# Rescheduling of the attention weighting, maxima negation, layer norm and expert feed-forward steps, with a tidier constant set-up

A Trainium2 kernel in raw Bass, reviewed for correctness before it was run.

## The reference

~~~python
import numpy as np
import jax
import jax.numpy as jnp
def _softmax(x, axis=-1):
    return jax.nn.softmax(x, axis=axis)
def _gelu(x):
    return jax.nn.gelu(x, approximate=True)
def _silu(x):
    return jax.nn.silu(x)
def _sigmoid(x):
    return jax.nn.sigmoid(x)
def _layernorm(x, axis=-1, eps=1e-05):
    m = jnp.mean(x, axis=axis, keepdims=True)
    v = jnp.var(x, axis=axis, keepdims=True)
    return (x - m) / jnp.sqrt(v + eps)
def _scatter_add(tgt, idx, src, axis=0):
    return tgt.at[idx].add(src)
def _segment_sum(src, seg, n):
    return jax.ops.segment_sum(src, seg, n)
kernel_name = 'mk_seq_postln_d1_jaxref_r4_981e43'
def setup_inputs(seed: int=0):
    np.random.seed(seed)
    _w = jnp.asarray
    def _L0_attn_setup():
        import jax, jax.numpy as jnp
        import numpy as np
        import math
        N_HEAD = 16
        def _causal_attn(q, k, v):
            d_k = q.shape[-1]
            s = jnp.einsum('bhqd,bhkd->bhqk', q, k) / math.sqrt(d_k)
            L, S = (q.shape[-2], k.shape[-2])
            mask = jnp.tril(jnp.ones((L, S), dtype=bool))
            s = jnp.where(mask, s, -jnp.inf)
            a = jax.nn.softmax(s, axis=-1)
            return jnp.einsum('bhqk,bhkd->bhqd', a, v)
        key = jax.random.key(seed)
        ks = jax.random.split(key, 8)
        B, T, C = (2, 512, 256)
        scale = 0.02
        return {'x': jax.random.normal(ks[0], (B, T, C), dtype=jnp.float32), 'W_attn': jax.random.normal(ks[1], (C, 2 * C), dtype=jnp.float32) * scale, 'b_attn': jnp.zeros((2 * C,), dtype=jnp.float32), 'W_k2': jax.random.normal(ks[2], (C, C), dtype=jnp.float32) * scale, 'b_k2': jnp.zeros((C,), dtype=jnp.float32), 'W_proj': jax.random.normal(ks[3], (C, C), dtype=jnp.float32) * scale, 'b_proj': jnp.zeros((C,), dtype=jnp.float32)}
    _L0_attn_in = _L0_attn_setup()
    def _L0_ffn_setup():
        import jax, jax.numpy as jnp
        import numpy as np
        NUM_EXPERTS = 8
        HIDDEN = 256
        INTER = 256
        BATCH = 2
        SEQ = 256
        TOP_K = 2
        SWIGLU_ALPHA = 1.702
        LIMIT = 7.0
        def _grouped_mm(x, w, expert_ids):
            onehot = jax.nn.one_hot(expert_ids, w.shape[0], dtype=x.dtype)
            y_all = jnp.einsum('tk,ekn->etn', x, w)
            return jnp.einsum('te,etn->tn', onehot, y_all)
        def _gpt_oss_swiglu(x):
            gate = jnp.minimum(x[..., ::2], LIMIT)
            up = jnp.clip(x[..., 1::2], -LIMIT, LIMIT)
            glu = gate * jax.nn.sigmoid(gate * SWIGLU_ALPHA)
            return (up + 1.0) * glu
        key = jax.random.key(seed)
        ks = jax.random.split(key, 7)
        hidden_states = jax.random.normal(ks[0], (BATCH, SEQ, HIDDEN), jnp.float32)
        router_indices = jax.random.randint(ks[1], (BATCH * SEQ, TOP_K), 0, NUM_EXPERTS)
        routing_weights = jax.nn.softmax(jax.random.normal(ks[2], (BATCH * SEQ, NUM_EXPERTS), jnp.float32), axis=-1)
        scale = 0.02
        gate_up_proj = jax.random.normal(ks[3], (NUM_EXPERTS, HIDDEN, 2 * INTER), jnp.float32) * scale
        gate_up_proj_bias = jax.random.normal(ks[4], (NUM_EXPERTS, 2 * INTER), jnp.float32) * scale
        down_proj = jax.random.normal(ks[5], (NUM_EXPERTS, INTER, HIDDEN), jnp.float32) * scale
        down_proj_bias = jax.random.normal(ks[6], (NUM_EXPERTS, HIDDEN), jnp.float32) * scale
        return {'hidden_states': hidden_states, 'router_indices': router_indices, 'routing_weights': routing_weights, 'gate_up_proj': gate_up_proj, 'gate_up_proj_bias': gate_up_proj_bias, 'down_proj': down_proj, 'down_proj_bias': down_proj_bias}
    _L0_ffn_in = _L0_ffn_setup()
    _d = {'L0_attn_x': _L0_attn_in['x'], 'L0_attn_W_attn': _L0_attn_in['W_attn'], 'L0_attn_b_attn': _L0_attn_in['b_attn'], 'L0_attn_W_k2': _L0_attn_in['W_k2'], 'L0_attn_b_k2': _L0_attn_in['b_k2'], 'L0_attn_W_proj': _L0_attn_in['W_proj'], 'L0_attn_b_proj': _L0_attn_in['b_proj'], 'L0_ffn_router_indices': _L0_ffn_in['router_indices'], 'L0_ffn_routing_weights': _L0_ffn_in['routing_weights'], 'L0_ffn_gate_up_proj': _L0_ffn_in['gate_up_proj'], 'L0_ffn_gate_up_proj_bias': _L0_ffn_in['gate_up_proj_bias'], 'L0_ffn_down_proj': _L0_ffn_in['down_proj'], 'L0_ffn_down_proj_bias': _L0_ffn_in['down_proj_bias']}
    _x0 = _d['L0_attn_x']
    _d['L0_attn_x'] = jax.random.normal(jax.random.fold_in(jax.random.key(seed), 1), (32, 512, 256), dtype=_x0.dtype)
    del _x0
    return _d
def reference(L0_attn_x, L0_attn_W_attn, L0_attn_b_attn, L0_attn_W_k2, L0_attn_b_k2, L0_attn_W_proj, L0_attn_b_proj, L0_ffn_router_indices, L0_ffn_routing_weights, L0_ffn_gate_up_proj, L0_ffn_gate_up_proj_bias, L0_ffn_down_proj, L0_ffn_down_proj_bias):
    def _L0_attn_ref(x, W_attn, b_attn, W_k2, b_k2, W_proj, b_proj):
        import jax, jax.numpy as jnp
        import numpy as np
        import math
        N_HEAD = 16
        def _causal_attn(q, k, v):
            d_k = q.shape[-1]
            s = jnp.einsum('bhqd,bhkd->bhqk', q, k) / math.sqrt(d_k)
            L, S = (q.shape[-2], k.shape[-2])
            mask = jnp.tril(jnp.ones((L, S), dtype=bool))
            s = jnp.where(mask, s, -jnp.inf)
            a = jax.nn.softmax(s, axis=-1)
            return jnp.einsum('bhqk,bhkd->bhqd', a, v)
        B, T, C = x.shape
        H = N_HEAD
        d = C // H
        qk = x @ W_attn + b_attn
        q, k = (qk[..., :C], qk[..., C:])
        q = q.reshape(B, T, H, d).transpose(0, 2, 1, 3)
        k = k.reshape(B, T, H, d).transpose(0, 2, 1, 3)
        v = x.reshape(B, T, H, d).transpose(0, 2, 1, 3)
        y = _causal_attn(q, k, v)
        e = v[:, :, 1:, :] - y[:, :, :-1, :]
        k2 = (x[:, :-1] @ W_k2 + b_k2).reshape(B, T - 1, H, d).transpose(0, 2, 1, 3)
        q2 = q[:, :, 1:, :]
        y2 = _causal_attn(q2, k2, e)
        y2 = jnp.concatenate([jnp.zeros_like(y2[:, :, :1, :]), y2], axis=2)
        def proj(t):
            return t.transpose(0, 2, 1, 3).reshape(B, T, C) @ W_proj + b_proj
        return proj(y) + proj(y2)
    def _L0_ffn_ref(hidden_states, router_indices, routing_weights, gate_up_proj, gate_up_proj_bias, down_proj, down_proj_bias):
        import jax, jax.numpy as jnp
        import numpy as np
        NUM_EXPERTS = 8
        HIDDEN = 256
        INTER = 256
        BATCH = 2
        SEQ = 256
        TOP_K = 2
        SWIGLU_ALPHA = 1.702
        LIMIT = 7.0
        def _grouped_mm(x, w, expert_ids):
            onehot = jax.nn.one_hot(expert_ids, w.shape[0], dtype=x.dtype)
            y_all = jnp.einsum('tk,ekn->etn', x, w)
            return jnp.einsum('te,etn->tn', onehot, y_all)
        def _gpt_oss_swiglu(x):
            gate = jnp.minimum(x[..., ::2], LIMIT)
            up = jnp.clip(x[..., 1::2], -LIMIT, LIMIT)
            glu = gate * jax.nn.sigmoid(gate * SWIGLU_ALPHA)
            return (up + 1.0) * glu
        B = hidden_states.shape[0]
        H = hidden_states.shape[-1]
        x = hidden_states.reshape(-1, H)
        M = x.shape[0]
        top_k = router_indices.shape[1]
        num_experts = gate_up_proj.shape[0]
        topk_weights = jnp.take_along_axis(routing_weights, router_indices, axis=1)
        flat_experts = router_indices.reshape(-1)
        sort_idx = jnp.argsort(flat_experts)
        sorted_pos = sort_idx // top_k
        expert_sorted = flat_experts[sort_idx]
        grouped = x[sorted_pos]
        gate_up = _grouped_mm(grouped, gate_up_proj, expert_sorted)
        gate_up = gate_up + gate_up_proj_bias[expert_sorted]
        inter = _gpt_oss_swiglu(gate_up)
        down = _grouped_mm(inter, down_proj, expert_sorted)
        down = down + down_proj_bias[expert_sorted]
        down = down * topk_weights.reshape(-1)[sort_idx][:, None]
        out = jnp.zeros((M, H), x.dtype).at[sorted_pos].add(down)
        return out.reshape(B, -1, H)
    x = L0_attn_x
    x = _layernorm(x + _L0_attn_ref(x, L0_attn_W_attn, L0_attn_b_attn, L0_attn_W_k2, L0_attn_b_k2, L0_attn_W_proj, L0_attn_b_proj), axis=-1)
    x = _layernorm(x + _L0_ffn_ref(x, L0_ffn_router_indices, L0_ffn_routing_weights, L0_ffn_gate_up_proj, L0_ffn_gate_up_proj_bias, L0_ffn_down_proj, L0_ffn_down_proj_bias), axis=-1)
    return x
_drawn_inputs = setup_inputs
def setup_inputs(seed=0):
    import zlib
    import numpy as np
    out = dict(_drawn_inputs(seed))
    spreads = {'L0_attn_b_attn': (0.0, 0.8), 'L0_attn_b_k2': (0.0, 2.0), 'L0_attn_b_proj': (0.0, 0.1)}
    factors = {'L0_attn_W_attn': 8.0,
     'L0_attn_W_k2': 8.0,
     'L0_ffn_routing_weights': 8.0,
     'L0_ffn_gate_up_proj': 8.0,
     'L0_ffn_gate_up_proj_bias': 29.498,
     'L0_ffn_down_proj': 8.0,
     'L0_ffn_down_proj_bias': 200.0}
    for name, (base, spread) in spreads.items():
        noise = np.random.default_rng([zlib.crc32(name.encode()), seed]).standard_normal(out[name].shape)
        drawn = base * np.exp(spread * noise) if base else spread * noise
        out[name] = jnp.asarray(drawn.astype(out[name].dtype))
    for name, factor in factors.items():
        out[name] = (out[name] * factor).astype(out[name].dtype)
    return out
~~~

## The kernel before

This version passed the check below.

Parts that the change does not touch are left out, as marked.

~~~python
from contextlib import ExitStack
import numpy as np
import concourse.bass as bass
from concourse import mybir
F32 = mybir.dt.float32
BF16 = mybir.dt.bfloat16
I32 = mybir.dt.int32
ALU = mybir.AluOpType
ACT = mybir.ActivationFunctionType
P = 128
HEADS, HEAD_DIM = 16, 16
GROUP = 4
GROUPS = HEADS // GROUP
UNITS = 2 * GROUPS
SLOTS = 10
LEAD = 5
PARTS_Q = (0, 0, 1, 0, 2, 1)
PARTS_K = (0, 1, 0, 2, 0, 1)
TERMS = len(PARTS_Q)
SCORE_ROWS = TERMS * HEAD_DIM
MAX_PARTS = 3
MASKED = -1e30
LN_EPS = 1e-5
HUGE = 3e38
TWO_ONES = np.array([0x3F803F80], np.uint32).view(np.float32).item()
SWIGLU_ALPHA, LIMIT = 1.702, 7.0
KEY_BANKS = [[(h, 0, 0)] for h in range(4)] + [[(h, 3, 0), (h, 1, 128)] for h in range(4)] + [
    [(0, 2, 0), (1, 2, 256)], [(2, 2, 0), (3, 2, 256)]]
BANK_OF = {(h, kb): (n, col) for n, parts in enumerate(KEY_BANKS) for h, kb, col in parts}
MAX_BANKS = [[(h, 3, 0)] for h in range(4)] + [[(h, 2, 0), (h, 0, 384)] for h in range(4)] + [
    [(0, 1, 0), (1, 1, 256)], [(2, 1, 0), (3, 1, 256)]]
TRIANGLES = [(512, 2, 1), (512, 2, 1), (512, 2, 2), (512, 2, 2), (256, 4, 1)]
WEIGH_0A, WEIGH_0B = 6, 8
WEIGH_1 = 10
WEIGH_3, WEIGH_2 = 1, 2
COPY_AFTER = 1
FINISH = 5
REST_AFTER, LOW_AFTER = 1, 5
NEG_LOW_AFTER = 3
PIECES = {(7, 8): ('k', 0),
          (0, 8): ('q', 0),
          (1, 8): ('k', 1),
          (2, 8): ('q', 1),
          (4, 8): ('k2', 0),
          (5, 8): ('k2', 1)}
TRANSPOSE_X = ((7, 2), (7, 5))
NEGATE_FIRST, NEGATE_SECOND = 7, 3
NEXT_BATCH = (5, 3)
LOAD_RESID, ADD_BIAS = (1, 0), (1, 7)
TRANSPOSE_Y = ((1, 2), (1, 5))
PROJECT_OUT = ((2, 2), (2, 3), (3, 2), (3, 3))
LAYER_NORMS = (3, 5)
FFN_SLOTS = (1, 3, 4, 6, 7, 8, 9)
class Signal:
    def __init__(self, semaphore):
        self.semaphore, self.count = semaphore, 0
class Queue:
    def __init__(self):
        self.steps, self.waited = [], {}
    def add(self, make, waits=(), signal=None, by=1):
        fresh = []
        for point in waits:
            if point is None:
                continue
            sig, value = point
            if self.waited.get(id(sig), 0) < value:
                self.waited[id(sig)] = value
                fresh.append((sig.semaphore, value))
        self.steps.append((make, fresh, signal.semaphore if signal else None, by))
        if signal:
            signal.count += by
            return signal, signal.count
# ... lines 73 to 80 left out
def build_layer(nc, x, w_attn, b_attn, w_k2, b_k2, w_proj, b_proj,
                router_indices, routing_weights, w_up, b_up, w_down, b_down, out):
    batches, tokens, width = x.shape
    blocks = tokens // P
    halves = width // P
    heads_half = HEADS // halves
    experts, _, inter2 = w_up.shape
    inter = inter2 // 2
    routed = router_indices.shape[0]
    assert (tokens, width) == (512, 256) and routed == tokens and inter == width and batches > 1
    end_of_units = UNITS * batches
    n_rows = experts * inter2 // P
    ctx = ExitStack()
    with ctx:
        def sb(name, shape, dt=F32):
            return ctx.enter_context(nc.sbuf_tensor(name, shape, dt))
        def ps(name, cols):
            return ctx.enter_context(nc.psum_tensor(name, [P, cols], F32))
        def signal(name):
            return Signal(ctx.enter_context(nc.semaphore(name)))
        ident = sb("ident", [P, P])
        wq = sb("wq", [P, halves, 2 * halves, P])
        wk2 = sb("wk2", [P, halves, halves, P])
        wp = sb("wp", [P, halves, width])
        bias_qk = sb("bias_qk", [P, 3 * halves])
        bias2 = sb("bias2", [P, width])
        stack_q = [sb(f"stack_q{i}", [P, HEADS, tokens], BF16) for i in range(2)]
        stack_k = [sb(f"stack_k{i}", [P, HEADS, tokens], BF16) for i in range(2)]
        stack_k2 = [sb(f"stack_k2{i}", [P, HEADS, tokens], BF16) for i in range(2)]
        RING = 6
        KEY_DEPTH, MAX_DEPTH = 2, 3
        prob = [sb(f"prob{i}", [P, 1024]) for i in range(RING)]
        value1 = sb("value1", [P, blocks, HEADS, 32])
        value2 = sb("value2", [P, blocks, HEADS, 32])
        x_in = [sb(f"x_in{i}", [P, blocks, width]) for i in range(2)]
        x_next = sb("x_next", [P, blocks, width])
        resid = sb("resid", [P, blocks, width])
        y_sum = [sb(f"y_sum{i}", [P, blocks, width]) for i in range(2)]
        y_second = [sb(f"y_second{i}", [P, blocks, GROUP, HEAD_DIM]) for i in range(2)]
        y_t = sb("y_t", [P, halves, tokens])
        x_t = sb("x_t", [P, halves, tokens])
        heads_t = sb("heads_t", [P, tokens])
        part_h = [sb(f"part_h{i}", [P, tokens], BF16) for i in range(2)]
        part_m = [sb(f"part_m{i}", [P, tokens], BF16) for i in range(2)]
        part_l = [sb(f"part_l{i}", [P, tokens], BF16) for i in range(2)]
        part_r = [sb(f"part_r{i}", [P, tokens]) for i in range(2)]
        max_cols = [sb(f"max_cols{i}", [P, 2, HEADS, blocks]) for i in range(2)]
        neg_h = sb("neg_h", [64, P], BF16)
        neg_m = sb("neg_m", [64, P], BF16)
        neg_l = sb("neg_l", [64, P], BF16)
        neg_r = sb("neg_r", [64, P])
        mask_rows = [sb(f"mask_rows{i}", [P, tokens], BF16) for i in range(2)]
        mask_first = sb("mask_first", [P, P], BF16)
        JUNK = 2
        junk = [sb(f"junk{i}", [P, tokens], BF16) for i in range(JUNK)]
        den = sb("den", [P, blocks, GROUP])
        rden = sb("rden", [P, blocks, GROUP])
        stats = sb("stats", [P, blocks, 6])
        mean_var = sb("mean_var", [P, blocks, 2])
        var_eps = sb("var_eps", [P, blocks])
        log_var = sb("log_var", [P, blocks])
        rstd = sb("rstd", [P, 5, blocks])
        shift = sb("shift", [P, blocks])
        eps_col = sb("eps_col", [P, 1])
        x1_routed = sb("x1_routed", [P, blocks, width])
        score_t = [ps(f"score_t{i}", 512) for i in range(KEY_DEPTH)]
        score = [ps(f"score{i}", 512) for i in range(MAX_DEPTH)]
        out_t = ps("out_t", 512)
        misc = ps("misc", 512)
        turn = ps("turn", 512)
        s_loadw = signal("s_loadw")
        s_rows = signal("s_rows")
        s_const = signal("s_const")
        s_consta = signal("s_consta")
        s_x = [signal(f"s_x{i}") for i in range(2)]
        s_next = signal("s_next")
        s_resid_in = signal("s_resid_in")
        s_stack = {(kind, hf): signal(f"s_stack_{kind}{hf}") for kind in ("q", "k", "k2") for hf in range(halves)}
        s_maxrow = [signal(f"s_maxrow{i}") for i in range(2)]
        s_out = signal("s_out")
        s_score_t = signal("s_score_t")
        s_score = signal("s_score")
# ... lines 163 to 172 left out
        s_ffn_in = signal("s_ffn_in")
        pe, act, dve, pool, sp = (Queue() for _ in range(5))
        raw_attn = prob[0][:, :].rearrange("p (h n) -> p h n", h=halves)
        raw_k2 = prob[1][:, 0:halves * width].rearrange("p (h n) -> p h n", h=halves)
        raw_bias = prob[2][:, 0:width]
        sp.add(lambda e: e.dma_start(raw_attn, w_attn.rearrange("(h p) n -> p h n", p=P)), signal=s_loadw, by=16)
        sp.add(lambda e: e.dma_start(raw_k2, w_k2.rearrange("(h p) n -> p h n", p=P)), signal=s_loadw, by=16)
        sp.add(lambda e: e.dma_start(wp[:, :, :], w_proj.rearrange("(h p) n -> p h n", p=P)), signal=s_loadw, by=16)
        sp.add(lambda e: e.dma_start(raw_bias, b_proj.rearrange("(o n) -> o n", o=1).to_broadcast([P, width])),
               signal=s_loadw, by=16)
        bias_rows = prob[3][0:3 * halves, 0:P]
        bias_sorted = prob[3][0:3 * halves, P:2 * P]
        sp.add(lambda e: e.dma_start(prob[3][0:2 * halves, 0:P], b_attn.rearrange("(r p) -> r p", p=P)), signal=s_loadw, by=16)
        sp.add(lambda e: e.dma_start(prob[3][2 * halves:3 * halves, 0:P], b_k2.rearrange("(r p) -> r p", p=P)), signal=s_loadw, by=16)
        weights_loaded = (s_loadw, s_loadw.count)
        pool.add(lambda e: e.memset(ident[:, :], 1.0), signal=s_const)
        made = pool.add(lambda e: e.memset(x_next[:, :, :], 0.0), signal=s_const)
        next_zeroed = made
        pool.add(lambda e: e.memset(value1[:, :, :, :], 1.0), signal=s_const)
        pool.add(lambda e: e.memset(value2[:, :, :, :], 1.0), signal=s_const)
        for tile in (mask_rows[0], mask_rows[1], mask_first):
            pool.add(lambda e, tile=tile: e.memset(tile[:, :], 0.0), signal=s_const)
        made = pool.add(lambda e: e.memset(eps_col[:, :], LN_EPS), signal=s_const)
        pool.add(lambda e: e.affine_select(out=ident[:, :], in_=ident[:, :], compare_op=ALU.is_equal, fill=0.0,
                                           base=0, pattern=[[1, P]], channel_multiplier=-1),
                 waits=[made], signal=s_const)
        for a in range(2):
            tri = mask_rows[a][:, tokens - P:tokens]
            pool.add(lambda e, tri=tri, a=a: e.affine_select(
                out=tri, in_=tri, compare_op=ALU.is_ge, fill=MASKED, base=-a, pattern=[[-1, P]],
                channel_multiplier=1), signal=s_const)
        made = pool.add(lambda e: e.affine_select(
            out=mask_first[:, :], in_=mask_first[:, :], compare_op=ALU.is_ge, fill=MASKED, base=-1,
            pattern=[[-1, P]], channel_multiplier=1), signal=s_const)
        constants = made
        R = SCORE_ROWS
        def as_words(stack, rows):
            return stack[R:R + rows, :, :].rearrange("p h t -> p (h t)").bitcast(F32)
        made = dve.add(lambda e: e.memset(as_words(stack_k2[0], 2 * MAX_PARTS), TWO_ONES), signal=s_consta)
        first_rows = sp.add(lambda e: e.dma_start(stack_k[0][R:R + MAX_PARTS, :, :], stack_k2[0][R + MAX_PARTS:R + 2 * MAX_PARTS, :, :]),
               waits=[made], signal=s_rows, by=16)
        sp.add(lambda e: e.dma_start(stack_k[1][R:R + MAX_PARTS, :, :], stack_k2[0][R + MAX_PARTS:R + 2 * MAX_PARTS, :, :]),
               signal=s_rows, by=16)
        sp.add(lambda e: e.dma_start(stack_k2[1][R + MAX_PARTS:R + 2 * MAX_PARTS, :, :], stack_k2[0][R + MAX_PARTS:R + 2 * MAX_PARTS, :, :]),
               signal=s_rows, by=16)
        made = dve.add(lambda e: e.memset(as_words(stack_k2[0], MAX_PARTS), 0.0), waits=[made], signal=s_consta)
        rows_ready = sp.add(lambda e: e.dma_start(stack_k2[1][R:R + MAX_PARTS, :, :], stack_k2[0][R:R + MAX_PARTS, :, :]),
                            waits=[made], signal=s_rows, by=16)
        dve.add(lambda e: e.memset(mask_first[0:1, 0:1], 0.0), waits=[constants], signal=s_consta)
        for piece in range(2 * halves):
            made = dve.add(lambda e, piece=piece: e.tensor_copy(
                wq[:, :, piece, :].rearrange("p c (d h) -> p c d h", d=HEAD_DIM),
                raw_attn[:, :, piece * P:(piece + 1) * P].rearrange("p c (h d) -> p c d h", d=HEAD_DIM)),
                waits=[weights_loaded], signal=s_consta)
        for hf in range(halves):
            made = dve.add(lambda e, hf=hf: e.tensor_copy(
                wk2[:, :, hf, :].rearrange("p c (d h) -> p c d h", d=HEAD_DIM),
                raw_k2[:, :, hf * P:(hf + 1) * P].rearrange("p c (h d) -> p c d h", d=HEAD_DIM)),
# ... lines 231 to 245 left out
        exp_done, mask_done = {}, {}
        pair_read = {}
        bank_max = {}
        unit_pv_done = {}
# ... lines 250 to 256 left out
        piece_history = []
        later = {}
        def put_off(slots, steps):
            later.setdefault(state["now"] + slots, []).append(steps)
        def run_put_off(now):
            for steps in later.pop(now, []):
                steps()
# ... lines 264 to 360 left out
        def negate_maxima(b, a):
            src = max_cols[b % 2][:, a, :, :].rearrange("p h q -> p (h q)")
            n = HEADS * blocks
            done = pe.add(lambda e: e.transpose(turn[0:n, 0:P], src, ident[:, :]),
                          waits=[unit_max_done[UNITS * b + GROUPS * a + GROUPS - 1]] + state["turn_read"], signal=s_pe)
            high = act.add(lambda e: e.activation(neg_h[:, :], turn[0:n, 0:P], ACT.Copy, scale=-1.0),
                           waits=[done, state["neg_sent"]], signal=s_act)
# ... lines 368 to 374 left out
            def low_steps():
# ... lines 376 to 385 left out
                max_rows_ready[b, a] = state["neg_sent"] = sent
            put_off(1, rest_step)
            put_off(NEG_LOW_AFTER, low_steps)
        def key_bank(unit, n):
            b, a, g = unit_parts(unit)
            queries, keys, ready = stacks(unit)
            number = SLOTS * unit + n
            pair = number // 2
            bank = score_t[number % KEY_DEPTH]
            rows = SCORE_ROWS + MAX_PARTS * (a + 1)
            ready = ready + [max_rows_ready[b, 0], max_rows_ready[b, a], rows_ready]
            for h, kb, col in KEY_BANKS[n]:
                head, queries_n = GROUP * g + h, tokens - P * kb
                last = (h, kb, col) == KEY_BANKS[n][-1]
                done = pe.add(lambda e, head=head, kb=kb, col=col, queries_n=queries_n: e.matmul(
                    bank[:, col:col + queries_n], keys[0:rows, head, kb * P:(kb + 1) * P],
                    queries[0:rows, head, kb * P:tokens], start=True, stop=True),
                    waits=ready + [exp_done.get(number - KEY_DEPTH)], signal=s_score_t if last else None)
            unit_scores_done[unit] = done
            tile = prob[pair % RING]
            exp_done[number] = act.add(
                lambda e: e.activation(tile[:, n % 2 * 512:n % 2 * 512 + 512], bank[:, :], ACT.Exp,
                                       scale=1.0 / np.sqrt(HEAD_DIM).item()),
                waits=[done, pair_read.get(pair - RING), weights_ready], signal=s_exp)
            if n % 2 == 0:
                return
            step, runs, cut = TRIANGLES[n // 2]
            view = tile[:, :].rearrange("p (r s) -> p r s", s=step)[:, :, 0:cut * P]
            pattern = [[0, runs], [0, cut], [1, P]]
            mask_done[pair] = pool.add(lambda e: e.affine_select(
                out=view, in_=view, compare_op=ALU.is_ge, fill=0.0, base=-a, pattern=pattern,
                channel_multiplier=-1), waits=[exp_done[number]], signal=s_mask)
        def weigh(unit, kb, first, count, start=False, stop=False):
            b, a, g = unit_parts(unit)
            value = value2 if a else value1
            ready = value2_ready[b, g] if a else value1_ready[b]
            for h in range(GROUP):
                n, col = BANK_OF[h, kb]
                pair = (SLOTS * unit + n) // 2
                at = n % 2 * 512 + col + first - P * kb
                done = pe.add(lambda e, h=h, pair=pair, at=at: e.matmul(
                    out_t[32 * h:32 * h + 32, first:first + count], value[:, kb, GROUP * g + h, :],
                    prob[pair % RING][:, at:at + count], start=start, stop=stop, skip_group_check=True),
                    waits=[mask_done[pair], ready, heads_copied.get(unit - 1)],
                    signal=s_pv if h == GROUP - 1 else None)
            return done
        def weigh_slot(slot, unit):
            pair = SLOTS // 2 * unit
            if 0 <= unit < end_of_units:
                if slot == WEIGH_0A:
                    weigh(unit, 0, 0, 2 * P, start=True)
                if slot == WEIGH_0B:
                    pair_read[pair] = pair_read[pair + 1] = weigh(unit, 0, 2 * P, 2 * P)
                if slot == WEIGH_1:
                    weigh(unit, 1, P, 3 * P)
            before = unit - 1
            if not 0 <= before < end_of_units:
                return
            pair = SLOTS // 2 * before
            if slot == WEIGH_1 - SLOTS:
                weigh(before, 1, P, 3 * P)
            if slot == WEIGH_3:
                pair_read[pair + 2] = pair_read[pair + 3] = weigh(before, 3, 3 * P, P)
            if slot == WEIGH_2:
                pair_read[pair + 4] = unit_pv_done[before] = weigh(before, 2, 2 * P, 2 * P, stop=True)
                put_off(COPY_AFTER, lambda: copy_heads(before))
        def copy_heads(unit):
            heads_copied[unit] = act.add(lambda e: e.activation(heads_t[:, :], out_t[:, :], ACT.Copy),
                                         waits=[unit_pv_done[unit], state["heads_read"]], signal=s_act)
        def finish_unit(unit):
            b, a, g = unit_parts(unit)
            for t in range(blocks):
                done = pe.add(lambda e, t=t: e.transpose(turn[:, t * P:(t + 1) * P], heads_t[:, t * P:(t + 1) * P], ident[:, :]),
                              waits=[heads_copied[unit]] + state["turn_read"], signal=s_pe if t == blocks - 1 else None)
            state["heads_read"] = done
            heads = turn[:, :].rearrange("p (t h w) -> p t h w", t=blocks, h=GROUP)
            chans = slice(g * GROUP * HEAD_DIM, (g + 1) * GROUP * HEAD_DIM)
            y = y_sum[b % 2][:, :, chans].rearrange("p t (h d) -> p t h d", d=HEAD_DIM)
# ... lines 464 to 479 left out
            def add_up():
                if a:
                    y_added[b] = state["second", g % 2] = pool.add(
                        lambda e: e.tensor_tensor(y, y, second, ALU.add),
                        waits=[made["normal"], value2_ready[b, g]], signal=s_pool)
                    return
                nxt = x_next[:, :, chans].rearrange("p t (h d) -> p t h d", d=HEAD_DIM)
                value2_ready[b, g] = state["next_free"] = pool.add(lambda e: e.tensor_tensor(
                    value2[:, :, GROUP * g:GROUP * g + GROUP, 0:HEAD_DIM], nxt, y, ALU.subtract),
                    waits=[made["normal"], next_loaded[b], constants, unit_pv_done.get(UNITS * (b - 1) + GROUPS + g)],
                    signal=s_pool)
            state["turn_read"] = []
            put_off(1, normalise)
            put_off(5, add_up)
        def transpose_y(b, hf):
            src = y_sum[b % 2]
# ... lines 496 to 504 left out
            put_off(1, copy_step)
        def project_out(b, pair, j):
            t = 2 * pair + j
            for c in range(halves):
# ... lines 509 to 524 left out
        def add_bias(b):
            wide = bass.AP(bias2[:, :].tensor, bias2[:, :].offset, [list(bias2[:, :].ap[0]), [0, blocks], [1, width]])
            state["biased"] = pool.add(lambda e: e.tensor_tensor(resid[:, :, :], resid[:, :, :], wide, ALU.add),
                                       waits=[resid_loaded[b], weights_ready], signal=s_pool)
        def variance_eps(aggregated):
            return pool.add(lambda e: e.tensor_scalar(var_eps[:, :], mean_var[:, :, 1], LN_EPS, None, ALU.add),
                            waits=[aggregated], signal=s_pool)
        def guess_rstd(v):
# ... lines 533 to 535 left out
        def refine_rstd(guess):
            s = pool.add(lambda e: e.tensor_tensor(rstd[:, 1, :], rstd[:, 0, :], rstd[:, 0, :], ALU.mult),
                         waits=[guess], signal=s_pool)
            s = pool.add(lambda e: e.tensor_tensor(rstd[:, 2, :], rstd[:, 1, :], var_eps[:, :], ALU.mult),
                         waits=[s], signal=s_pool)
            s = pool.add(lambda e: e.tensor_scalar(rstd[:, 3, :], rstd[:, 2, :], -0.5, 1.5, ALU.mult, ALU.add),
                         waits=[s], signal=s_pool)
            s = pool.add(lambda e: e.tensor_tensor(rstd[:, 4, :], rstd[:, 3, :], rstd[:, 0, :], ALU.mult),
                         waits=[s, state.get("applied")], signal=s_pool)
            s = pool.add(lambda e: e.tensor_tensor(log_var[:, :], mean_var[:, :, 0], rstd[:, 4, :], ALU.mult),
                         waits=[s], signal=s_pool)
            s = pool.add(lambda e: e.tensor_scalar(shift[:, :], log_var[:, :], -1.0, None, ALU.mult),
                         waits=[s], signal=s_pool)
            state["shifted"] = s
# ... lines 550 to 555 left out
        def layer_norm(dst, src, ready, after):
            made = {}
            def stats_step(t):
                made["s", t] = dve.add(lambda e: e.bn_stats(stats[:, t, :], src[:, t, :]),
                                       waits=[ready(), state.get("aggregated")], signal=s_dve)
            def aggregate():
                for t in range(blocks):
                    done = dve.add(lambda e, t=t: e.bn_aggr(mean_var[:, t, :], stats[:, t, :]),
                                   waits=[made["s", blocks - 1], state.get("shifted")], signal=s_dve)
                state["aggregated"] = done
            for t in range(blocks):
                put_off(1 + t, lambda t=t: stats_step(t))
            put_off(1 + blocks, aggregate)
            put_off(5 + blocks, lambda: made.update(v=variance_eps(state["aggregated"])))
            put_off(6 + blocks, lambda: made.update(g=guess_rstd(made["v"])))
            put_off(7 + blocks, lambda: made.update(r=refine_rstd(made["g"])))
            def apply_step(t):
                made["a"] = apply_block(dst, src, t, made["r"])
            for t in range(blocks):
                put_off(9 + blocks + t, lambda t=t: apply_step(t))
            put_off(9 + 2 * blocks, lambda: after(made["a"]))
        def store(b, ready):
            state["resid_free"] = sp.add(lambda e: e.dma_start(out[b].rearrange("(t p) c -> p t c", p=P), resid[:, :, :]),
                                         waits=[ready], signal=s_out, by=16)
        def extra(unit, slot):
            place = unit % UNITS
            ahead = (unit - place) // UNITS
            for c in range(halves):
                b = ahead + (2 if place == UNITS - 1 else 1)
                if (place, slot - c) in PIECES and 0 <= b < batches:
                    kind, hf = PIECES[place, slot - c]
                    project_piece(kind, b, hf, c)
            if (place, slot) in TRANSPOSE_X and 0 <= ahead + 2 < batches:
                transpose_x(ahead + 2, TRANSPOSE_X.index((place, slot)))
            if slot == 0 and place == NEGATE_FIRST and 0 <= ahead + 1 < batches:
                negate_maxima(ahead + 1, 0)
            if slot == 0 and place == NEGATE_SECOND and 0 <= ahead < batches:
                negate_maxima(ahead, 1)
            if (place, slot) == NEXT_BATCH and 0 <= ahead + 1 < batches:
                b = ahead + 1
                value1_ready[b] = dve.add(lambda e: e.tensor_copy(
                    value1[:, :, :, 0:HEAD_DIM], x_in[b % 2][:, :, :].rearrange("p t (h d) -> p t h d", d=HEAD_DIM)),
                    waits=[x_loaded[b], constants, unit_pv_done.get(UNITS * (b - 1) + GROUPS - 1)], signal=s_dve)
                state["x_free"][b + 2] = value1_ready[b]
                load_next(b)
# ... lines 601 to 603 left out
            if not 0 <= b < batches:
                return
            if (place, slot) == LOAD_RESID:
                load_resid(b)
            if (place, slot) == ADD_BIAS:
                add_bias(b)
            if (place, slot) in TRANSPOSE_Y:
                transpose_y(b, TRANSPOSE_Y.index((place, slot)))
            if (place, slot) in PROJECT_OUT:
                k = PROJECT_OUT.index((place, slot))
                project_out(b, k // 2, k % 2)
            if (place, slot) == LAYER_NORMS:
                if b == 0:
                    def keep(done):
                        state["resid_free"] = state["x1_routed"] = done
                    layer_norm(x1_routed, resid, lambda: state["attended"], keep)
                else:
                    layer_norm(resid, resid, lambda: state["attended"], lambda done: layer_norm(
                        resid, resid, lambda: done, lambda done: store(b, done)))
        spare = batches % 2
        last_batch = UNITS * (batches - 1)
        ffn_first = last_batch + UNITS - LEAD
        banks = [score[i][:, :] for i in range(MAX_DEPTH)]
        GATE, UP, DOWN = range(3)
# ... lines 628 to 689 left out
        def transpose_up_bias(k):
            for two in range(2):
                done = pe.add(lambda e, two=two: e.transpose(banks[k][0:64, two * n_rows:(two + 1) * n_rows],
                                                             gates_rows[:, two, :], ident[0:n_rows, 0:n_rows]),
                              waits=[f["loaded"], f["bank"][k]], signal=s_pe if two else None)
            turned = banks[k][0:64, 0:2 * n_rows].rearrange("p (w x f two) -> p w x f two", w=2, x=experts, two=2)
            def copy_step():
# ... lines 697 to 700 left out
                f["bank"][k] = odd
                f["up_b"] = sp.add(lambda e: e.dma_start(up_b[64:128, :], up_b_odd[0:64, :]), waits=[odd, even],
                                   signal=s_ffn_in, by=16)
            put_off(1, copy_step)
        def transpose_coef(k):
# ... lines 706 to 711 left out
            put_off(1, copy_step)
        def down_bias(pair, k):
            for j in range(2):
                t = 2 * pair + j
# ... lines 716 to 719 left out
            f["ffn", pair] = f["bank"][k] = dve.add(lambda e: e.tensor_tensor(
                ffn[:, rows, :], banks[k].rearrange("p (t c) -> p t c", t=2), x1_routed[:, rows, :], ALU.add),
                waits=[done, state["x1_routed"], f["free"]], signal=s_dve)
        def up_step(ex, fb, two):
            k = (GATE, UP)[two]
            i = (halves * ex + fb) % 2
            n = halves * ex + fb
            w = up_w[ex % 2]
            for c in range(halves):
                done = pe.add(lambda e, c=c: e.matmul(banks[k], w[:, c, 2 * P * fb + two:2 * P * (fb + 1):2], x1_t[:, c, :],
                                                      start=(c == 0), stop=(c == halves - 1)),
                              waits=[f["up_w", ex], f["x1_t"], f["bank"][k]], signal=s_pe if c == halves - 1 else None)
            if (fb, two) == (halves - 1, 1) and ex + 2 < experts:
                put_off(1, lambda: load_up(ex + 2, done))
            bias = up_b[:, (two * experts + ex) * halves + fb:(two * experts + ex) * halves + fb + 1]
            old = f.get(("inner", n - 2))
            if two == 0:
# ... lines 737 to 742 left out
                return
            lifted = f["bank"][k] = dve.add(lambda e: e.tensor_scalar(lift[i], banks[k], bias, LIMIT, ALU.add, ALU.min),
                                            waits=[done, f["up_b"], old], signal=s_dve)
            lifted = dve.add(lambda e: e.tensor_scalar(lift[i], lift[i], -LIMIT, 1.0, ALU.max, ALU.add),
                             waits=[lifted], signal=s_dve)
            m = {}
            def sigmoid_steps():
                s = dve.add(lambda e: e.tensor_scalar(sigm[i], sigm[i], HUGE, 1.0, ALU.min, ALU.add),
                            waits=[f["exp", n]], signal=s_dve)
                m["more"] = s
# ... lines 753 to 755 left out
            def glu_step():
                m["glu"] = pool.add(lambda e: e.tensor_tensor(sigm[i], gate[i], sigm[i], ALU.mult), waits=[m["s"]], signal=s_pool)
            def inner_step():
                f["inner", n] = dve.add(lambda e: e.tensor_tensor(inner[ex % 2][:, fb, :], lift[i], sigm[i], ALU.mult),
                                        waits=[m["glu"], lifted, f.get(("down_read", ex - 2))], signal=s_dve)
            put_off(1, sigmoid_steps)
            put_off(2, invert_steps)
            put_off(2, glu_step)
            put_off(3, inner_step)
        def down_step(ex, pair):
            k = DOWN
            for j in range(2):
                t = 2 * pair + j
                for c in range(halves):
                    done = pe.add(lambda e, t=t, j=j, c=c: e.matmul(
                        banks[k][:, j * width:(j + 1) * width], inner[ex % 2][:, c, t * P:(t + 1) * P],
                        down_w[ex % 2][:, c, :], start=(c == 0), stop=(c == halves - 1)),
                        waits=[f["inner", halves * ex + halves - 1], f["down_w", ex], f["bank"][k]],
                        signal=s_pe if (j, c) == (1, halves - 1) else None)
            if pair == 1:
                f["down_read", ex] = done
                if ex + 2 < experts:
                    put_off(1, lambda: load_down(ex + 2, done))
            for j in range(2):
                t = 2 * pair + j
                summed = dve.add(lambda e, t=t, j=j: e.scalar_tensor_tensor(
                    out=ffn[:, t, :], in0=banks[k][:, j * width:(j + 1) * width],
                    scalar=coef[:, t, ex:ex + 1], in1=ffn[:, t, :], op0=ALU.mult, op1=ALU.add),
                    waits=[done, f["ffn", pair]], signal=s_dve)
            f["bank"][k] = f["ffn", pair] = summed
        def store_routed(done):
            sp.add(lambda e: e.dma_start(out[0].rearrange("(t p) c -> p t c", p=P), x1_t.rearrange("p h (t c) -> p (h t) c", c=width)),
                   waits=[done], signal=s_out, by=16)
        ffn_steps = [ffn_loads, None, lambda: transpose_x1(0, GATE), lambda: transpose_x1(1, UP),
                     lambda: transpose_up_bias(DOWN), None, lambda: transpose_coef(GATE), None,
                     lambda: down_bias(0, UP), lambda: down_bias(1, DOWN)]
        for ex in range(experts + 1):
            for fb in range(halves):
                if ex < experts:
                    ffn_steps += [lambda ex=ex, fb=fb, two=two: up_step(ex, fb, two) for two in range(2)]
                else:
                    ffn_steps += [None, None]
                ffn_steps.append((lambda ex=ex, fb=fb: down_step(ex - 1, fb)) if ex else None)
        ffn_steps.append(lambda: layer_norm(x1_t.rearrange("p h (t c) -> p (h t) c", c=width), ffn,
                                            lambda: f["ffn", 1], store_routed))
        ffn_steps.reverse()
        act.add(lambda e: e.preload_act_table_set("natural_log_exp_and_others") or None)
        load_x(0)
        load_x(1)
        for unit in range(-UNITS - 1, end_of_units + UNITS):
            for slot in range(SLOTS):
                if 0 <= unit < end_of_units:
                    key_bank(unit, slot)
                if 0 <= unit + LEAD < end_of_units:
                    max_bank(unit + LEAD, slot)
                state["now"] = SLOTS * unit + slot
                weigh_slot(slot, unit)
                if slot == FINISH and 0 <= unit - 1 < end_of_units:
                    finish_unit(unit - 1)
                extra(unit, slot)
                if unit >= ffn_first and (slot in FFN_SLOTS or unit >= end_of_units) and ffn_steps:
                    step = ffn_steps.pop()
                    if step:
                        step()
                run_put_off(state["now"])
        assert not ffn_steps
        while later:
            state["now"] = min(later)
            run_put_off(state["now"])
        block = ctx.enter_context(nc.Block())
        @block.sync
        def _(engine):
            sp.run(engine)
            engine.wait_ge(s_out.semaphore, s_out.count)
        @block.gpsimd
        def _(engine):
            pool.run(engine)
        @block.scalar
        def _(engine):
            act.run(engine)
        @block.tensor
        def _(engine):
            pe.run(engine)
        @block.vector
        def _(engine):
            dve.run(engine)
NAMES = ["L0_attn_x", "L0_attn_W_attn", "L0_attn_b_attn", "L0_attn_W_k2", "L0_attn_b_k2", "L0_attn_W_proj",
         "L0_attn_b_proj", "L0_ffn_router_indices", "L0_ffn_routing_weights", "L0_ffn_gate_up_proj",
         "L0_ffn_gate_up_proj_bias", "L0_ffn_down_proj", "L0_ffn_down_proj_bias"]
def kernel(**inputs):
# ... lines 846 to 849 left out
    for name in NAMES:
        a = np.ascontiguousarray(inputs[name])
        arrays[name] = a
        args.append(nc.dram_tensor(name, a.shape, mybir.dt.from_np(a.dtype), kind="ExternalInput").ap())
    shape = arrays["L0_attn_x"].shape
    args.append(nc.dram_tensor("layer_out", shape, F32, kind="ExternalOutput").ap())
# ... lines 856 to 859 left out
~~~

## The change

The change retunes the hand-made slot schedule of a fused attention, layer-norm and mixture-of-experts layer. The first key block is weighed in one full-width matmul per head. The low parts of the negated maxima and the next batch's values are issued earlier, the layer-norm applies are spread out, and the expert steps are reordered and thinned in the tail, with the routed batch's final layer norm issued last. Dead set-up code (`eps_col`, `first_rows`) goes, so the identity build waits only for its own memset.

~~~diff
--- before.py
+++ after.py
@@ -29,29 +29,30 @@
 BANK_OF = {(h, kb): (n, col) for n, parts in enumerate(KEY_BANKS) for h, kb, col in parts}
 MAX_BANKS = [[(h, 3, 0)] for h in range(4)] + [[(h, 2, 0), (h, 0, 384)] for h in range(4)] + [
     [(0, 1, 0), (1, 1, 256)], [(2, 1, 0), (3, 1, 256)]]
 TRIANGLES = [(512, 2, 1), (512, 2, 1), (512, 2, 2), (512, 2, 2), (256, 4, 1)]
-WEIGH_0A, WEIGH_0B = 6, 8
-WEIGH_1 = 10
-WEIGH_3, WEIGH_2 = 1, 2
+WEIGH_0 = 6
+WEIGH_1, WEIGH_3, WEIGH_2 = 0, 1, 2
 COPY_AFTER = 1
 FINISH = 5
 REST_AFTER, LOW_AFTER = 1, 5
-NEG_LOW_AFTER = 3
+NEG_LOW_AFTER = 2
 PIECES = {(7, 8): ('k', 0),
           (0, 8): ('q', 0),
           (1, 8): ('k', 1),
           (2, 8): ('q', 1),
           (4, 8): ('k2', 0),
           (5, 8): ('k2', 1)}
 TRANSPOSE_X = ((7, 2), (7, 5))
 NEGATE_FIRST, NEGATE_SECOND = 7, 3
-NEXT_BATCH = (5, 3)
+NEXT_BATCH = (5, 1)
 LOAD_RESID, ADD_BIAS = (1, 0), (1, 7)
 TRANSPOSE_Y = ((1, 2), (1, 5))
 PROJECT_OUT = ((2, 2), (2, 3), (3, 2), (3, 3))
 LAYER_NORMS = (3, 5)
+APPLY_STEP = 2
 FFN_SLOTS = (1, 3, 4, 6, 7, 8, 9)
+FFN_TAIL_STEP = 3
 class Signal:
     def __init__(self, semaphore):
         self.semaphore, self.count = semaphore, 0
 class Queue:
@@ -140,9 +141,8 @@
         var_eps = sb("var_eps", [P, blocks])
         log_var = sb("log_var", [P, blocks])
         rstd = sb("rstd", [P, 5, blocks])
         shift = sb("shift", [P, blocks])
-        eps_col = sb("eps_col", [P, 1])
         x1_routed = sb("x1_routed", [P, blocks, width])
         score_t = [ps(f"score_t{i}", 512) for i in range(KEY_DEPTH)]
         score = [ps(f"score{i}", 512) for i in range(MAX_DEPTH)]
         out_t = ps("out_t", 512)
@@ -191,9 +191,9 @@
         pool.add(lambda e: e.memset(value1[:, :, :, :], 1.0), signal=s_const)
         pool.add(lambda e: e.memset(value2[:, :, :, :], 1.0), signal=s_const)
         for tile in (mask_rows[0], mask_rows[1], mask_first):
             pool.add(lambda e, tile=tile: e.memset(tile[:, :], 0.0), signal=s_const)
-        made = pool.add(lambda e: e.memset(eps_col[:, :], LN_EPS), signal=s_const)
+        made = (s_const, 1)
         pool.add(lambda e: e.affine_select(out=ident[:, :], in_=ident[:, :], compare_op=ALU.is_equal, fill=0.0,
                                            base=0, pattern=[[1, P]], channel_multiplier=-1),
                  waits=[made], signal=s_const)
         for a in range(2):
@@ -208,9 +208,9 @@
         R = SCORE_ROWS
         def as_words(stack, rows):
             return stack[R:R + rows, :, :].rearrange("p h t -> p (h t)").bitcast(F32)
         made = dve.add(lambda e: e.memset(as_words(stack_k2[0], 2 * MAX_PARTS), TWO_ONES), signal=s_consta)
-        first_rows = sp.add(lambda e: e.dma_start(stack_k[0][R:R + MAX_PARTS, :, :], stack_k2[0][R + MAX_PARTS:R + 2 * MAX_PARTS, :, :]),
+        sp.add(lambda e: e.dma_start(stack_k[0][R:R + MAX_PARTS, :, :], stack_k2[0][R + MAX_PARTS:R + 2 * MAX_PARTS, :, :]),
                waits=[made], signal=s_rows, by=16)
         sp.add(lambda e: e.dma_start(stack_k[1][R:R + MAX_PARTS, :, :], stack_k2[0][R + MAX_PARTS:R + 2 * MAX_PARTS, :, :]),
                signal=s_rows, by=16)
         sp.add(lambda e: e.dma_start(stack_k2[1][R + MAX_PARTS:R + 2 * MAX_PARTS, :, :], stack_k2[0][R + MAX_PARTS:R + 2 * MAX_PARTS, :, :]),
@@ -431,19 +431,15 @@
             return done
         def weigh_slot(slot, unit):
             pair = SLOTS // 2 * unit
             if 0 <= unit < end_of_units:
-                if slot == WEIGH_0A:
-                    weigh(unit, 0, 0, 2 * P, start=True)
-                if slot == WEIGH_0B:
-                    pair_read[pair] = pair_read[pair + 1] = weigh(unit, 0, 2 * P, 2 * P)
-                if slot == WEIGH_1:
-                    weigh(unit, 1, P, 3 * P)
+                if slot == WEIGH_0:
+                    pair_read[pair] = pair_read[pair + 1] = weigh(unit, 0, 0, tokens, start=True)
             before = unit - 1
             if not 0 <= before < end_of_units:
                 return
             pair = SLOTS // 2 * before
-            if slot == WEIGH_1 - SLOTS:
+            if slot == WEIGH_1:
                 weigh(before, 1, P, 3 * P)
             if slot == WEIGH_3:
                 pair_read[pair + 2] = pair_read[pair + 3] = weigh(before, 3, 3 * P, P)
             if slot == WEIGH_2:
@@ -571,10 +567,10 @@
             put_off(7 + blocks, lambda: made.update(r=refine_rstd(made["g"])))
             def apply_step(t):
                 made["a"] = apply_block(dst, src, t, made["r"])
             for t in range(blocks):
-                put_off(9 + blocks + t, lambda t=t: apply_step(t))
-            put_off(9 + 2 * blocks, lambda: after(made["a"]))
+                put_off(9 + blocks + APPLY_STEP * t, lambda t=t: apply_step(t))
+            put_off(9 + blocks + APPLY_STEP * (blocks - 1) + 1, lambda: after(made["a"]))
         def store(b, ready):
             state["resid_free"] = sp.add(lambda e: e.dma_start(out[b].rearrange("(t p) c -> p t c", p=P), resid[:, :, :]),
                                          waits=[ready], signal=s_out, by=16)
         def extra(unit, slot):
@@ -789,21 +785,17 @@
         ffn_steps = [ffn_loads, None, lambda: transpose_x1(0, GATE), lambda: transpose_x1(1, UP),
                      lambda: transpose_up_bias(DOWN), None, lambda: transpose_coef(GATE), None,
                      lambda: down_bias(0, UP), lambda: down_bias(1, DOWN)]
         for ex in range(experts + 1):
-            for fb in range(halves):
-                if ex < experts:
-                    ffn_steps += [lambda ex=ex, fb=fb, two=two: up_step(ex, fb, two) for two in range(2)]
-                else:
-                    ffn_steps += [None, None]
-                ffn_steps.append((lambda ex=ex, fb=fb: down_step(ex - 1, fb)) if ex else None)
-        ffn_steps.append(lambda: layer_norm(x1_t.rearrange("p h (t c) -> p (h t) c", c=width), ffn,
-                                            lambda: f["ffn", 1], store_routed))
+            ups = [(lambda ex=ex, fb=fb, two=two: up_step(ex, fb, two)) if ex < experts else None
+                   for fb in range(halves) for two in range(2)]
+            downs = [(lambda ex=ex, fb=fb: down_step(ex - 1, fb)) if ex else None for fb in range(halves)]
+            ffn_steps += ups[0:3] + downs[0:1] + ups[3:4] + downs[1:2]
         ffn_steps.reverse()
         act.add(lambda e: e.preload_act_table_set("natural_log_exp_and_others") or None)
         load_x(0)
         load_x(1)
-        for unit in range(-UNITS - 1, end_of_units + UNITS):
+        for unit in range(-UNITS - 2, end_of_units + UNITS):
             for slot in range(SLOTS):
                 if 0 <= unit < end_of_units:
                     key_bank(unit, slot)
                 if 0 <= unit + LEAD < end_of_units:
@@ -812,14 +804,19 @@
                 weigh_slot(slot, unit)
                 if slot == FINISH and 0 <= unit - 1 < end_of_units:
                     finish_unit(unit - 1)
                 extra(unit, slot)
-                if unit >= ffn_first and (slot in FFN_SLOTS or unit >= end_of_units) and ffn_steps:
+                turn_of_ffn = slot % FFN_TAIL_STEP == 0 if unit >= end_of_units else unit >= ffn_first and slot in FFN_SLOTS
+                if turn_of_ffn and ffn_steps:
                     step = ffn_steps.pop()
                     if step:
                         step()
                 run_put_off(state["now"])
         assert not ffn_steps
+        while later:
+            state["now"] = min(later)
+            run_put_off(state["now"])
+        layer_norm(x1_t.rearrange("p h (t c) -> p (h t) c", c=width), ffn, lambda: f["ffn", 1], store_routed)
         while later:
             state["now"] = min(later)
             run_put_off(state["now"])
         block = ctx.enter_context(nc.Block())
~~~

## The check

The check is the build for the chip, then a run in the instruction-level simulator with its race detector on. The run must end, and the outputs must be finite and agree with the reference within bounds. The ways it can end:

A. it passes
B. a data race: two accesses to the same memory (SBUF, PSUM or DRAM) that nothing orders, a PSUM bank conflict among them
C. a semaphore race: a wait that different increments can meet, or an increment or clear that is not ordered with a wait and can change what the wait sees
D. deadlock or hang: instructions wait on each other for ever, whether the build finds the cycle, the simulator stops, or the run times out
E. NaN or inf turns up in an output or on the way
F. wrong values: finite, but they differ from the reference by more than the check allows
G. a read of memory that was never written or still holds another tile's data, or an access out of bounds
H. the build refuses the kernel: no space, an operand or instruction that the hardware rules do not allow, or a check of the builder such as low-precision accumulation
I. the chip stops the program with an error

## The review, before the run

**Constant set-up on the Pool queue (least trusted).**
- The Pool memsets signal `s_const` in this order: `ident` 1, `x_next` 2, `value1` 3, `value2` 4, `mask_rows[0]` 5, `mask_rows[1]` 6, `mask_first` 7.
- Before, `made` was the eighth memset (`eps_col`). The identity `affine_select` waited for 8, and since the queue is in order that wait also covered the three mask selects behind it, which carry no `waits`.
- Now `made = (s_const, 1)`. That covers `ident` only.
- The selects on `mask_rows[a][:, tokens - P:tokens]` and `mask_first` read and rewrite bytes of memsets 5, 6 and 7. No Pool wait reaches 5, 6 or 7 before them. What remains is same-engine program order.
- Elsewhere the kernel never relies on that order. `refine_rstd` waits on every Pool step, `bn_stats` waits on DVE's own `aggregated`, and the Pool subtract into `value2` waits on Pool's own `constants`.
- The Trainium skill's GPSIMD page says consecutive Pool instructions are not a barrier between cores. These selects stay on the same partitions, so one core's own order may save the values on silicon. A detector that orders accesses only through semaphores would still report a write against a read and a write.
- Later readers wait for `constants`, now 11, which is counted correctly. `next_zeroed` stays at 2.

**Weighing.**
- `weigh(unit, 0, 0, tokens, start=True)` reads banks n = 0..3 at column 0, 512 wide. Each head fills one PSUM bank width on its own 32-partition quadrant, so `start` clears only that quadrant.
- It waits for `mask_done` of pairs 0 and 1 (issued by slot 3) and for `heads_copied[unit-1]` (slot 3). Safe.
- Ring reuse is safe: pair 5u+1 waits for `pair_read[5(u-1)]`, now recorded at slot 6 of unit u-1.
- `WEIGH_1 = 0` is the old `10 - SLOTS`.

**`NEXT_BATCH = (5, 1)`.**
- `unit_pv_done` of place 3 is recorded at (4,2).
- The last `next_free` comes from `add_up`: finish at (4,5) plus 5 gives (5,0), one slot before use. Tight but safe.

**`NEG_LOW_AFTER = 2`.** The rest step runs at +1, so it is still issued first. The maxima rows are ready before place 4 or the next batch uses them.

**Layer norm.**
- The applies run at +13, +15, +17 and +19, and `after` at +20.
- Two norms take 40 slots from (3,5), so the store is issued at (7,5), before the next `load_resid` at (1,0).
- The shared `stats`, `mean_var` and `rstd` keep the `aggregated`, `shifted` and `applied` waits.
- The routed norm now runs after a full drain, so it never interleaves with batch 31's norms.

**Feed-forward.**
- There are 10 + 9·6 = 64 steps. Slots available are 5·7 + 8·4 = 67, so `assert not ffn_steps` holds.
- `up(ex,1,0)` needs `("inner", n-2)` recorded. It comes four steps after `up(ex-1,1,1)`, at least five slots, against `put_off(3)`.
- `down(ex-1,0)` is five steps after the producing up step.
- `down_read[ex-2]` is recorded in the group before its use.
- PSUM reuse goes through `f["bank"][k]`.
- Every wait names an already issued step, so no cycle arises.

**Other.** Starting at `-UNITS - 2` adds a unit at place 6 in which nothing fires. The removed names are not used in any shown line. Arithmetic is unchanged.

Chances: A 27%, B 63%, C 2%, D 2%, E 1%, F 2%, G 1%, H 2%, I 0%.

Forecast: B

## The result

The version failed with a data race.

~~~text
RaceCondition: Single-core race (core 0)
READ(mask_rows0) without proper synchronization with prior op WRITE(mask_rows0) which is Pool instruction #9, but this READ is only synchronized with Pool instructions through #5.
Prior Instruction I-2081 :  PL Memset out=[dt.bfloat16@mask_rows0_set:[[512, 128], [1, 512]]] mode=Const constant=0  update:S[s_const]++1
Current Instruction I-2086 :  PL TensorScalarAffineSelect out=[dt.bfloat16@mask_rows0_set+384:[[512, 128], [1, 128]]] in=[R[Pool_val_-246811958_2087], dt.bfloat16@mask_rows0_set+384:[[512, 128], [1, 128]]] base=0 pattern=[[-1, 128]] channel_multiplier=1 compare_op=AluOpType.is_ge fill_value=nan  update:S[s_const]++1
~~~

## The repair

A later version passed the same check. Against the failing version:

~~~diff
--- before.py
+++ after.py
@@ -186,19 +186,19 @@
         sp.add(lambda e: e.dma_start(prob[3][2 * halves:3 * halves, 0:P], b_k2.rearrange("(r p) -> r p", p=P)), signal=s_loadw, by=16)
         weights_loaded = (s_loadw, s_loadw.count)
         pool.add(lambda e: e.memset(ident[:, :], 1.0), signal=s_const)
         made = pool.add(lambda e: e.memset(x_next[:, :, :], 0.0), signal=s_const)
         next_zeroed = made
         pool.add(lambda e: e.memset(value1[:, :, :, :], 1.0), signal=s_const)
         pool.add(lambda e: e.memset(value2[:, :, :, :], 1.0), signal=s_const)
         for tile in (mask_rows[0], mask_rows[1], mask_first):
             pool.add(lambda e, tile=tile: e.memset(tile[:, :], 0.0), signal=s_const)
-        made = (s_const, 1)
+        made = (s_const, s_const.count)
         pool.add(lambda e: e.affine_select(out=ident[:, :], in_=ident[:, :], compare_op=ALU.is_equal, fill=0.0,
                                            base=0, pattern=[[1, P]], channel_multiplier=-1),
                  waits=[made], signal=s_const)
         for a in range(2):
             tri = mask_rows[a][:, tokens - P:tokens]
             pool.add(lambda e, tri=tri, a=a: e.affine_select(
                 out=tri, in_=tri, compare_op=ALU.is_ge, fill=MASKED, base=-a, pattern=[[-1, P]],
                 channel_multiplier=1), signal=s_const)
         made = pool.add(lambda e: e.affine_select(
~~~

## Why

**The fault.** The Pool queue first issues seven memsets that signal `s_const`: `ident` (1), `x_next` (2), `value1` (3), `value2` (4), `mask_rows[0]` (5), `mask_rows[1]` (6) and `mask_first` (7). Four `affine_select` instructions follow. Only the first of them, on `ident`, carries `waits=[made]`. The two on `tri` and the one on `mask_first` carry none, so they inherit whatever the Pool engine has already waited for.

Before the change, `made` was the signal of the eighth memset, `eps_col`. Waiting for 8 on `ident` therefore ordered all seven earlier memsets before every select behind it. The one wait did two jobs, and only the first shows in its own line.

The change deleted the `eps_col` memset and wrote `made = (s_const, 1)`. That value is enough for `ident`. It says nothing about memsets 5, 6 and 7, whose bytes the next three selects read and rewrite in place.

**How the message comes about.** The prior instruction is the Pool memset of `mask_rows0`. The current one is the `TensorScalarAffineSelect` with `base=0` and output at `+384`. That is the `a = 0` trip, since `tokens - P` is 384 and `base=-a` is 0.

The tool calls the memset Pool instruction #9 and says the read is synchronized only through #5. By count, `mask_rows[0]` is the fifth memset and `ident` the first, four apart, as #9 and #5 are. So #5 fits the `ident` memset, which is exactly what the wait for 1 covers. What the Pool instructions numbered before `ident` are is not shown.

Both instructions are on Pool and in program order. The detector does not accept that order as synchronization.

**The repair.** Its only changed line is `made = (s_const, s_const.count)`. At that point the count is 7, so the select on `ident` waits for all seven memsets, and the selects queued behind it are ordered as well. This puts back a real completion wait on every producer, so it cures the missing order and does not merely silence the check. `eps_col` stays deleted, so its removal was harmless in itself. The fault was the value chosen in its place.

Nothing else differs between the failing and the passing version. The weighing, `NEG_LOW_AFTER`, `NEXT_BATCH`, layer-norm and feed-forward changes are all in the version that passed, and have nothing to do with this failure.

**What is not settled.** The selects on `mask_rows[1]` and `mask_first` lack the same order, against memsets 6 and 7. The run stopped at the first report, so whether they would be reported next is not run. The message prints `fill_value=nan` although the code passes `MASKED`. It also shows a register operand, and the evidence does not explain how the two relate.

## On a chip

Harm on a chip is doubtful and was not run. The Trainium skill's GPSIMD page says each core serves its own 16 partitions of every instruction and describes stale reads only of partitions that a different core wrote; here memset and select cover the same partitions, but the page does not state that one core's write has landed before its own next read. If a late memset write did land after the select, part of a causal mask would be lost.

## The review in hindsight

The review named the cause and chose the right letter. The deciding step was to number the `s_const` increments and set them against the new value: "That covers `ident` only", followed by noticing that the three later selects carry no `waits` and had leaned on the first one's. It also foresaw that program order on Pool would not satisfy the detector.

One support was worded too widely. "Elsewhere the kernel never relies on that order" speaks for the whole kernel, although parts of it are left out. The three cited cases (`refine_rstd`, `bn_stats`, the subtract into `value2`) do show the author waiting on the same engine, and that was enough for the argument. The reuse and slot counts it called safe stand beside a later version that passed with those parts unchanged.

## What to carry to other kernels

When a wait value is lowered or its producer removed, list every instruction behind it on the same queue that carries no wait of its own for the producers it touches, because one early wait may be ordering them all. Count the increments: compare the new value with the number of the last producer that each of those instructions touches. Do not count program order on Pool as synchronization; this check refused a memset followed by an in-place select. Taking the value from the semaphore's running count after the last producer, as the repair does, lets the number follow when set-up lines are removed.
